# Latent attention with feed-forward layer, then selective scan with routed adapters

A Trainium2 kernel in Tile, and a series of changes to it. Each change is traced through the code, then its result is given.

The first layer normalizes `x`, runs latent attention and a gated feed-forward block over half the tokens at a time, and interleaves the two through Python generators such as `gate_up` and `down`, which `go` advances a few steps at a time. The second layer works batch by batch over 128 scan steps (`total = B * PER`), and the table `at`, filled by `put`, says which convolution, projection, routing and output pieces are issued at each step. Most matrix products land in PSUM tiles of tag `mm`, which has three slots in `psmm`; ScalarE, VectorE and GpSimd process the results, and `dt` and `du` pass through DRAM tiles to be respread over partitions. Tile supplies the semaphores and slot waits, while `tc.manual_schedule()` keeps each engine's instructions in the order the code writes them. The pools in `l0` are closed before `act` opens in their space.

## The kernel

This version passes the check below.

~~~python
from contextlib import ExitStack
from functools import partial
import concourse.bass as bass
import concourse.tile as tile
from concourse import mybir
from concourse._compat import with_exitstack
F16 = mybir.dt.float16
F32 = mybir.dt.float32
F32R = mybir.dt.float32r
AF = mybir.ActivationFunctionType
ALU = mybir.AluOpType
AX = mybir.AxisListType
PSUM = bass.MemoryType.PSUM
DRAM = bass.MemoryType.DRAM
P = 128
B, S, D = 4, 256, 512
T = B * S
NTB = T // P
HC = D // P
NH, KVL, QL = 32, 4, 12
M = 1792
MC = M // P
DIN, NST, KC, RK = 1024, 16, 4, 32
DC = DIN // P
NE, LR = 8, 16
NG = 4
NB = P // NG
LN_EPS = 1e-5
RMS_EPS = 1e-6
C_ID, C_REP, C_MK, C_MQ, C_REV, C_BLK, C_END = 0, 128, 256, 260, 264, 280, 344
V_CW, V_CB, V_DB, V_AL, V_D, V_END = 0, 4, 5, 6, 22, 23
@with_exitstack
def block_kernel(
    ctx: ExitStack,
    tc: tile.TileContext,
    x_d: bass.AP,
    cst_d: bass.AP,
    wlat_d: bass.AP,
    wqk_d: bass.AP,
    blat_d: bass.AP,
    wvt_d: bass.AP,
    wo_d: bass.AP,
    bo_d: bass.AP,
    wgu_d: bass.AP,
    wd_d: bass.AP,
    inx_d: bass.AP,
    inz_d: bass.AP,
    vec_d: bass.AP,
    xp_d: bass.AP,
    dtw_d: bass.AP,
    lnw_d: bass.AP,
    ow_d: bass.AP,
    base_d: bass.AP,
    rl_d: bass.AP,
    lb_d: bass.AP,
    out_d: bass.AP,
):
    nc = tc.nc
    mm = nc.tensor.matmul
    ctx.enter_context(tc.manual_schedule())
    keep = ctx.enter_context(tc.tile_pool(name="keep", bufs=1))
    x = keep.tile([P, NTB, D], F32, name="x")
    cst = keep.tile([P, C_END], F32, name="cst")
    def load_block(tb, eng):
        eng.dma_start(x[:, tb, :], x_d[tb * P : (tb + 1) * P, :])
    load_block(0, nc.scalar)
    nc.sync.dma_start(cst, cst_d)
    load_block(1, nc.scalar)
    load_block(2, nc.sync)
    load_block(3, nc.sync)
    ident = cst[:, C_ID : C_ID + P]
    rep = cst[:, C_REP : C_REP + P]
    eps = keep.tile([P, 3], F32, name="eps")
    nc.vector.memset(eps[:, 0:1], LN_EPS)
    nc.vector.memset(eps[:, 1:2], RMS_EPS)
    nc.vector.memset(eps[:, 2:3], -1.0)
    l0 = ctx.enter_context(ExitStack())
    psmm = ctx.enter_context(tc.tile_pool(name="psmm", bufs=3, space=PSUM))
    ps0 = ExitStack()
    pssc = ps0.enter_context(tc.tile_pool(name="pssc", bufs=2, space=PSUM))
    psav = ps0.enter_context(tc.tile_pool(name="psav", bufs=1, space=PSUM))
    att = ExitStack()
    ap1 = att.enter_context(tc.tile_pool(name="att", bufs=1, side="right"))
    wlat = ap1.tile([P, HC, QL + P], F32, name="wlat")
    nc.sync.dma_start(wlat, wlat_d)
    wqk = ap1.tile([QL, 1 + 2 * P], F32, name="wqk")
    nc.sync.dma_start(wqk, wqk_d)
    blat = ap1.tile([P, 3], F32, name="blat")
    nc.sync.dma_start(blat, blat_d)
    mat = l0.enter_context(tc.tile_pool(name="mat", bufs=1))
    m_att = mat.tile([P, 2, D], F32, name="m_att")
    live = {}
    fold = ExitStack()
    make = fold.enter_context(tc.tile_pool(name="fold", bufs=1))
    bo = mat.tile([1, D + P], F32, name="bo")
    idh = ident.rearrange("p (g h r) -> p g h r", g=4, h=4)
    zq = make.tile([P, 4, 4 + P], F32, name="zq")
    nc.gpsimd.memset(zq, 0.0)
    zs = make.tile([40, 4, P], F32, name="zs")
    nc.gpsimd.memset(zs, 0.0)
    zz = make.tile([40, S], F32, name="zz")
    nc.gpsimd.memset(zz, 0.0)
    selq = ap1.tile([P, 4, 4 + P], F32R, name="selq")
    selk = ap1.tile([40, 4, P], F32R, name="selk")
    ks = ap1.tile([40, S], F32R, name="ks")
    mask = ap1.tile([P, 8], F32, name="mask")
    zk = ap1.tile([P, NTB, 56], F32, name="zk")
    nc.gpsimd.memset(zk, 0.0)
    mpl2 = []
    for i in range(2):
        t = ap1.tile([P, 2, 4, 32], F32, name=f"mpl{i}")
        nc.gpsimd.memset(t, 0.0)
        mpl2.append(t)
    def selections():
        zh = zq[:, :, 4:].rearrange("p g (h r) -> p g h r", h=4)
        for r in (0, 8):
            nc.gpsimd.tensor_copy(zh[:, :, :, r : r + 4], idh[:, :, :, 0:4])
        nc.gpsimd.tensor_copy(selq, zq)
        for h4 in range(4):
            for k in range(2):
                nc.gpsimd.tensor_copy(
                    zs[32 * k : 32 * k + 8, h4, 32 * h4 + 8 * k : 32 * h4 + 8 * k + 8].rearrange(
                        "p (a r) -> p a r", a=2
                    ),
                    ident[32 * k : 32 * k + 8, 32 * k : 32 * k + 4].unsqueeze(1)
                    .to_broadcast([8, 2, 4]),
                )
            nc.gpsimd.tensor_copy(
                zs[0:8, h4, 32 * h4 + 16 : 32 * h4 + 24], ident[0:8, 4:5].to_broadcast([8, 8])
            )
        nc.gpsimd.tensor_copy(selk, zs)
        nc.gpsimd.tensor_copy(ks, zz)
    def masks():
        nc.vector.tensor_reduce(
            mask, ident.rearrange("p (h r) -> p r h", h=4)[:, 16:24, :], AX.X, ALU.add
        )
        nc.vector.tensor_scalar_mul(mask, mask, -1.0)
    def fold_load():
        live["wvt"] = ffn.tile([P, 4, P], F32, tag="g", name="wvt", bufs=2)
        nc.sync.dma_start(live["wvt"], wvt_d)
        live["wo"] = ap1.tile([P, 4, D], F32, tag="pe", name="wo", bufs=2)
        nc.sync.dma_start(live["wo"], wo_d)
        nc.sync.dma_start(bo, bo_d)
    def fold_att(hf):
        wvt, wo = live["wvt"], live["wo"]
        pm = psmm.tile([P, D], F32, tag="mm", name="pm")
        for c in range(2):
            mm(pm, lhsT=wvt[:, 2 * hf + c, :], rhs=wo[:, 2 * hf + c, :],
               start=(c == 0), stop=(c == 1 and hf == 1))
        if hf == 0:
            mm(pm, lhsT=bo[:, D : D + P], rhs=bo[:, 0:D], start=False, stop=True)
        nc.scalar.copy(m_att[:, hf, :], pm)
    tok = {}
    def ln_begin(th):
        tok[th] = (
            ap1.tile([P, HC, 512], F32, tag="pe", name="xnT", bufs=2),
            tuple(ffn.tile([P, HC, 512], F32R, tag=f"x{n}", name=f"x{n}") for n in ("hi", "lo")),
            ap1.tile([P, 4, 2], F32, tag="ln_mv", name="mv"),
            ap1.tile([P, 4], F32, tag="ln_rs", name="rs"),
        )
    def ln_stats(th, i):
        mv = tok[th][2]
        st = ap1.tile([P, 6], F32, tag="ln_st", name="st", bufs=2)
        nc.vector.bn_stats(st, x[:, 4 * th + i, :])
        nc.vector.bn_aggr(mv[:, i, :], st)
    def ln_root(th, i, n):
        mv, rs = tok[th][2:]
        nc.scalar.activation(rs[:, i : i + n], mv[:, i : i + n, 1], AF.Sqrt, bias=eps[:, 0:1])
    def ln_scale(th, i, n):
        mv, rs = tok[th][2:]
        nc.vector.reciprocal(rs[:, i : i + n], rs[:, i : i + n])
        for k in range(i, i + n):
            xn = ap1.tile([P, D], F32, tag="ln_xn", name="xn", bufs=2)
            nc.vector.tensor_scalar(
                xn, x[:, 4 * th + k, :], mv[:, k, 0:1], rs[:, k : k + 1], ALU.subtract, ALU.mult
            )
            tok[th, k] = xn
    def ln_turn(th, i):
        xnT, (hi, lo) = tok[th][:2]
        pt = psmm.tile([P, HC, P], F32, tag="mm", name="pt")
        for hc in range(HC):
            nc.tensor.transpose(pt[:, hc, :], tok[th, i][:, hc * P : (hc + 1) * P], ident)
        w = slice(i * P, (i + 1) * P)
        nc.scalar.copy(hi[:, :, w], pt)
        nc.scalar.copy(xnT[:, :, w], pt)
        tok[th, i] = pt
    def ln_rest(th, i):
        hi, lo = tok[th][1]
        w = slice(i * P, (i + 1) * P)
        nc.vector.tensor_tensor(lo[:, :, w], tok[th, i], hi[:, :, w].bitcast(F32), ALU.subtract)
    qs, kms = {}, {}
    def latents(b):
        xnT = tok[b // 2][0][:, :, b % 2 * S : (b % 2 + 1) * S]
        pl = psmm.tile([P, 2, S], F32, tag="mm", name="pl")
        for hc in range(HC):
            mm(pl[:8, 0, :], lhsT=wlat[:, hc, QL : QL + 8], rhs=xnT[:, hc, :],
               start=(hc == 0), stop=(hc == HC - 1))
        kT = ap1.tile([8, S], F32, tag="kT", name="kT")
        nc.scalar.activation(kT, pl[:8, 0, :], AF.Identity, bias=blat[0:8, 2:3])
        nc.scalar.copy(ks[0:8, :], kT)
        nc.vector.tensor_tensor(ks[32:40, :], kT, ks[0:8, :].bitcast(F32), ALU.subtract)
        yield
        pc = psmm.tile([P, 2, S], F32, tag="mm", name="pc")
        for hc in range(HC):
            mm(pc[:QL, 0, :], lhsT=wlat[:, hc, 0:QL], rhs=xnT[:, hc, :],
               start=(hc == 0), stop=(hc == HC - 1))
        cq = ap1.tile([P, 512], F32, tag="rd", name="cq")[:QL, 0:S]
        nc.scalar.activation(cq, pc[:QL, 0, :], AF.Identity, bias=wqk[:, 0:1])
        yield
        km = ap1.tile([P, 4, S], F32R, tag="km", name="km", bufs=2)
        for h in range(2):
            p = psmm.tile([P, 2, S], F32, tag="mm", name="pkm")
            for i in range(2):
                mm(p[:, i, :], lhsT=selk[:, 2 * h + i, :], rhs=ks, start=True, stop=True)
            (nc.scalar.copy if h else nc.vector.tensor_copy)(km[:, 2 * h : 2 * h + 2, :], p)
        kms[b] = km
        yield
        pq = psmm.tile([P, 2, S], F32, tag="mm", name="pq")
        q8 = ap1.tile([P, 2, S], F32, tag="q8", name="q8")
        for hf in range(2):
            mm(pq[:, hf, :], lhsT=wqk[:, 1 + hf * P : 1 + (hf + 1) * P], rhs=cq,
               start=True, stop=True)
        for hf in range(2):
            nc.vector.tensor_scalar(
                q8[:, hf, :], pq[:, hf, :], blat[:, hf : hf + 1], 1.0 / KVL**0.5,
                ALU.add, ALU.mult,
            )
        part = [ap1.tile([P, 2, S], F32R, tag=f"q{n}", name=f"q{n}") for n in ("hi", "lo")]
        nc.scalar.copy(part[0], q8)
        nc.vector.tensor_tensor(part[1], q8, part[0].bitcast(F32), ALU.subtract)
        yield
        pz = psmm.tile([P, 2, 8], F32, tag="mm", name="pz")
        for i in range(2):
            nc.tensor.transpose(pz[:, i, :], kT[:, i * P : (i + 1) * P], ident[0:8, 0:8])
        nc.vector.tensor_copy(zk[:, 2 * b : 2 * b + 2, 24:32], pz)
        yield
        qg = ap1.tile([P, 4, 2, S], F32R, tag="qg", name="qg", bufs=2)
        qs[b] = qg
        for gq in range(4):
            p = psmm.tile([P, 2, S], F32, tag="mm", name="pqg")
            for hf in range(2):
                for k in range(2):
                    mm(p[:, hf, :], lhsT=selq[:, gq, 4 - 4 * k : 4 - 4 * k + P],
                       rhs=part[k][:, hf, :], start=(k == 0), stop=(k == 1))
            (nc.scalar.copy if gq % 2 else nc.vector.tensor_copy)(qg[:, gq], p)
            yield
    def scores_max(b, j):
        gq, hf, qb = j // 4, j // 2 % 2, j % 2
        sc = pssc.tile([P, 2, 512], F32, tag="sc", name="sc")
        for hp in range(2):
            mm(sc[:, hp, :], lhsT=qs[b][:, gq, hf, qb * P : (qb + 1) * P],
               rhs=kms[b][:, 2 * hp : 2 * hp + 2, :], start=True, stop=True)
        nc.vector.tensor_reduce(
            mpl2[b % 2][:, qb, :, 16 + 2 * gq + hf].rearrange("p (a i) -> p a i", a=2),
            sc.rearrange("p a (i k) -> p a i k", i=2), AX.X, ALU.max,
        )
    def put_max(b):
        pm = psmm.tile([P, S], F32, tag="mm", name="pmT")
        for qb in range(2):
            nc.tensor.transpose(
                pm[:, qb * P : (qb + 1) * P], mpl2[b % 2][:, qb].rearrange("p h r -> p (h r)"),
                ident,
            )
        for gq in range(4):
            for hf in range(2):
                g = 2 * gq + hf
                q = qs[b][:, gq, hf, :]
                nc.vector.scalar_tensor_tensor(
                    q, pm, mask[:, g : g + 1], q.bitcast(F32), ALU.mult, ALU.add
                )
    avs, pes = {}, {}
    def attend(b, k, t):
        c, h4 = k // 4, k % 4
        if t == 0:
            pes[b, k] = ap1.tile([P, 4, 512], F32, tag="pe", name="pe", bufs=2)
        sc = pssc.tile([P, 2, 512], F32, tag="sc", name="scT")
        for j in range(2):
            mm(sc[:, j, :], lhsT=kms[b][:, h4, c * P : (c + 1) * P], rhs=qs[b][:, 2 * t + j],
               start=True, stop=True)
        nc.scalar.activation(pes[b, k][:, 2 * t : 2 * t + 2, :], sc, AF.Exp)
    def weigh(b, k):
        c, h4 = k // 4, k % 4
        if k == 0:
            avs[b] = psav.tile([P, 2, S], F32, tag="av", name="av")
        for gq in range(4):
            mm(avs[b][32 * gq : 32 * gq + 32].rearrange("p a b -> p (a b)"),
               lhsT=zk[:, 2 * b + c, 24 - 8 * h4 : 56 - 8 * h4], rhs=pes[b, k][:, gq, :],
               start=(c == 0 and h4 == 0), stop=(c == 1 and h4 == 3))
    def normalize(b, ff):
        o8 = ap1.tile([P, 2, S], F32, tag="q8", name="o8")
        nc.scalar.copy(o8, avs[b])
        go(ff, 3)
        pd = psmm.tile([P, 2, S], F32, tag="mm", name="pden")
        mm(pd.rearrange("p a b -> p (a b)"), lhsT=rep, rhs=o8.rearrange("p a b -> p (a b)"),
           start=True, stop=True)
        rd = ap1.tile([P, 2, S], F32, tag="rd", name="rd")
        for i in range(2):
            w = slice(i * P, (i + 1) * P)
            nc.vector.reciprocal(rd[:, :, w], pd[:, :, w])
            nc.vector.tensor_tensor(
                o8ns[b // 2][:, :, b % 2 * S + i * P : b % 2 * S + (i + 1) * P],
                o8[:, :, w], rd[:, :, w], ALU.mult,
            )
            if i == 0:
                go(ff, 1)
    o8ns, hids, wgus = {}, {}, {}
    NW = 2 * MC
    def load_w(i):
        if i < 2 * NW:
            t = ffn.tile([P, HC, P], F32R, tag="wgu", name="wgu", bufs=5)
            nc.gpsimd.dma_start(t, wgu_d[i % NW // 2, :, i % 2])
            wgus[i] = t
    def gate_up(th):
        hi, lo = hids[th]
        xs = tok[th][1]
        for m in range(MC):
            for k in range(2):
                i = th * NW + 2 * m + k
                load_w(i + 4)
                if th == 0 and k == 0 and m % 2 == 1:
                    nc.gpsimd.dma_start(wd[:, m - 1 : m + 1, :], wd_d[:, m - 1 : m + 1, :])
                ps = psmm.tile([P, 512], F32, tag="mm", name="pg" if k == 0 else "pu")
                for hc in range(HC):
                    for j in range(2):
                        mm(ps, lhsT=wgus[i][:, hc, :], rhs=xs[j][:, hc, :],
                           start=(hc == 0 and j == 0), stop=(hc == HC - 1 and j == 1))
                    if hc < HC - 1:
                        yield
                if k == 0:
                    g = ffn.tile([P, 512], F32, tag="g", name="g", bufs=2)
                    nc.scalar.activation(g, ps, AF.Silu)
                else:
                    nc.vector.tensor_tensor(g, g, ps, ALU.mult)
                    nc.gpsimd.tensor_copy(hi[:, m, :], g)
                    nc.vector.tensor_tensor(lo[:, m, :], g, hi[:, m, :].bitcast(F32), ALU.subtract)
                yield
    def down(th, i):
        tb = 4 * th + i
        po = psmm.tile([P, D], F32, tag="mm", name="po")
        for hf in range(2):
            mm(po, lhsT=o8ns[th][:, hf, i * P : (i + 1) * P], rhs=m_att[:, hf, :],
               start=(hf == 0), stop=False)
        yield
        for m in range(MC):
            for j in range(2):
                mm(po, lhsT=hids[th][j][:, m, i * P : (i + 1) * P], rhs=wd[:, m, :],
                   start=False, stop=(m == MC - 1 and j == 1))
            if m < MC - 1 or th:
                yield
        nc.vector.tensor_tensor(x[:, tb, :], x[:, tb, :], po, ALU.add)
        yield
    def go(gen, n=1000):
        for _ in range(n):
            if next(gen, 1) == 1:
                break
    def hidden(th):
        o8ns[th] = hid.tile([P, 2, 512], F32, tag="o8n", name="o8n")
        hids[th] = tuple(
            hid.tile([P, MC, 512], F32R, tag=f"h{n}", name=f"h{n}") for n in ("hi", "lo")
        )
    def attention(b, ff, after, first, step, side=()):
        put_max(b)
        go(ff, first)
        side = list(side)
        for k in range(8):
            attend(b, k, 0)
            go(ff, 1)
            attend(b, k, 1)
            go(ff, 1)
            if after:
                scores_max(b + 1, 2 * k)
            if k:
                weigh(b, k - 1)
            if after:
                scores_max(b + 1, 2 * k + 1)
            go(ff, step - 2)
            if side:
                f, *args = side.pop(0)
                f(*args)
        go(ff, 1)
        weigh(b, 7)
        go(ff, 1)
        normalize(b, ff)
    ffn = att.enter_context(tc.tile_pool(name="ffn", bufs=1, side="right"))
    nc.scalar.preload_act_table_set("sqrt_and_others")
    selections()
    fold.close()
    for i in range(4):
        load_w(i)
    ln_begin(0)
    for i in range(2):
        ln_stats(0, i)
        ln_root(0, i, 1)
    for i in range(4):
        ln_scale(0, i, 1)
        ln_turn(0, i)
        if i < 2:
            ln_stats(0, i + 2)
            ln_root(0, i + 2, 1)
        if i:
            ln_rest(0, i - 1)
    ln_rest(0, 3)
    fold_load()
    for tb in range(4, NTB):
        load_block(tb, nc.sync)
    hid = l0.enter_context(tc.tile_pool(name="hid", bufs=1))
    wd = hid.tile([P, MC, D], F32R, name="wd")
    hidden(0)
    ff = gate_up(0)
    masks()
    first, second = latents(0), latents(1)
    for _ in range(9):
        go(first, 1)
        go(ff, 1)
    for j in range(16):
        scores_max(0, j)
        if j in (4, 8):
            fold_att(j // 8)
            go(ff, 1)
        else:
            go(ff, 2 if j % 3 else 1)
        if j % 2 == 1:
            go(second, 1)
    go(second)
    attention(0, ff, True, 8, 4)
    attention(1, ff, False, 8, 2, [(ln_begin, 1)] + [(ln_stats, 1, i) for i in range(4)]
              + [(ln_root, 1, 0, 4), (ln_scale, 1, 0, 2)])
    go(ff)
    ff = (0 for i in range(4) for _ in down(0, i))
    go(ff, 4)
    for i in range(4):
        ln_turn(1, i)
        go(ff, 2)
        if i == 1:
            ln_scale(1, 2, 2)
        ln_rest(1, i)
        go(ff, 1)
    first, second = latents(2), latents(3)
    for _ in range(9):
        go(first, 1)
        go(ff, 1)
    for j in range(16):
        scores_max(2, j)
        go(ff, 2)
        if j % 2 == 1:
            go(second, 1)
    go(second)
    go(ff)
    hidden(1)
    ff = gate_up(1)
    attention(2, ff, True, 10, 4)
    attention(3, ff, False, 10, 4)
    go(ff)
    att.close()
    ps0.close()
    w1 = ctx.enter_context(tc.tile_pool(name="w1", bufs=1, side="right"))
    psx = ctx.enter_context(tc.tile_pool(name="psx", bufs=1, space=PSUM))
    psy = ctx.enter_context(tc.tile_pool(name="psy", bufs=1, space=PSUM))
    psb = ctx.enter_context(tc.tile_pool(name="psb", bufs=1, space=PSUM))
    scr = ctx.enter_context(tc.tile_pool(name="scr", bufs=4, space=DRAM))
    HALF = DC // 2
    NP = DC // 2
    NU = NST // NG
    PER = DC * NU
    xns, xcs, nrms, dts, szs, crows = {}, {}, {}, {}, {}, {}
    def weights(d, c0):
        t = w1.tile([P, 2, HC, P], F32, tag="w_in", name="w_in", bufs=3)
        nc.sync.dma_start(t, d[:, c0 : c0 + 2])
        return t
    w_of = {}
    w_of["x", 0, 0] = weights(inx_d, 0)
    vec = w1.tile([P, DC, V_END], F32, name="vec")
    nc.sync.dma_start(vec, vec_d)
    w_of["x", 0, 1] = weights(inx_d, 2)
    xpw = w1.tile([P, DC, 64], F32, name="xpw")
    nc.sync.dma_start(xpw, xp_d)
    lnw = w1.tile([64, 1], F32, name="lnw")
    nc.sync.dma_start(lnw, lnw_d)
    dtw = w1.tile([RK, DIN], F32, name="dtw")
    nc.sync.dma_start(dtw, dtw_d)
    w_of["x", 0, 2] = weights(inx_d, 4)
    al = w1.tile([P, DC, NG, NST], F32, tag="u", name="al")
    for n in range(NG):
        for k in range(NG):
            nc.sync.dma_start(
                al[n * NB : (n + 1) * NB, :, k, :],
                vec_d[k * NB : (k + 1) * NB, :, V_AL : V_AL + NST],
            )
    aneg = w1.tile([P, DC, NG, NU], F32, name="aneg")
    stack = w1.tile([P, NB], F32, name="stack")
    bcsel = w1.tile([64, 2, NU, P], F32, name="bcsel")
    nc.vector.tensor_copy(
        bcsel.rearrange("p k g (n j) -> p (k g n) j", n=NG),
        ident[0:64, RK : RK + 2 * NST].unsqueeze(2).to_broadcast([64, 2 * NST, NB]),
    )
    nc.vector.tensor_reduce(stack, ident.rearrange("p (n j) -> p j n", n=NG), AX.X, ALU.add)
    dgs = w1.tile([P, DC, P], F32, name="dgs")
    pads = []
    for i in range(2):
        t = w1.tile([P, 2, KC - 1 + S], F32, name=f"pad{i}")
        nc.gpsimd.memset(t[:, :, 0 : KC - 1], 0.0)
        pads.append(t)
    decay = []
    def decay_tile(pool):
        t = pool.tile([P, NG, S], F32, name=f"decay{len(decay)}")
        nc.gpsimd.memset(t[:, :, 0:1], 0.0)
        decay.append(t)
    decay_tile(w1)
    decay_tile(w1)
    ysum = psy.tile([P, S], F32, name="ysum")
    brow = [psb.tile([P, 2, S], F32, name=f"brow{i}") for i in range(2)]
    def odd(b):
        return act if b % 2 else w1
    def exp_set():
        nc.scalar.preload_act_table_set("natural_log_exp_and_others")
    def norm_stats(b):
        mv = w1.tile([P, 2, 2], F32, tag="mv1", name="mv1", bufs=2)
        for i in range(2):
            st = w1.tile([P, 6], F32, tag="st1", name="st1", bufs=2)
            nc.vector.bn_stats(st, x[:, 2 * b + i, :])
            nc.vector.bn_aggr(mv[:, i, :], st)
        rs = w1.tile([P, 2], F32, tag="rsn", name="rsn", bufs=2)
        nc.scalar.activation(rs, mv[:, :, 1], AF.Sqrt, bias=eps[:, 0:1])
        exp_set()
        live["ln", b] = mv, rs
    def norm_scale(b):
        mv, rs = live["ln", b]
        nc.vector.reciprocal(rs, rs)
        sh = w1.tile([P, 2], F32, tag="sh1", name="sh1", bufs=2)
        nc.vector.scalar_tensor_tensor(sh, mv[:, :, 0], -1.0, rs, ALU.mult, ALU.mult)
        out = []
        for i in range(2):
            t = w1.tile([P, D], F32, tag="xnt", name="xnt", bufs=2)
            nc.scalar.activation(t, x[:, 2 * b + i, :], AF.Identity, bias=sh[:, i : i + 1],
                                 scale=rs[:, i : i + 1])
            out.append(t)
        live["xnt", b] = out
    def norm_turn(b, i):
        pt = psmm.tile([P, HC, P], F32, tag="mm", name="pt")
        for hc in range(HC):
            nc.tensor.transpose(pt[:, hc, :], live["xnt", b][i][:, hc * P : (hc + 1) * P], ident)
        live["pt", b, i] = pt
    def norm_copy(b, i):
        if i == 0:
            xns[b] = odd(b).tile([P, HC, S], F32, tag="xn1T", name="xn1T")
        nc.scalar.copy(xns[b][:, :, i * P : (i + 1) * P], live["pt", b, i])
    def px_mm(b, p, i):
        if i == 0:
            live["px", b, p] = psmm.tile([P, 2, S], F32, tag="mm", name="px")
        w, px = w_of["x", b, p], live["px", b, p]
        for hc in range(HC):
            mm(px[:, i, :], lhsT=w[:, i, hc, :], rhs=xns[b][:, hc, :],
               start=(hc == 0), stop=(hc == HC - 1))
    def conv_in(b, p):
        px = live["px", b, p]
        nc.scalar.copy(pads[p % 2][:, :, KC - 1 :], px)
        for i in range(2):
            v = vec[:, 2 * p + i, :]
            nc.scalar.activation(px[:, i, :], px[:, i, :], AF.Identity, bias=v[:, V_CB : V_CB + 1],
                                 scale=v[:, V_CW + KC - 1 : V_CW + KC])
    def conv_taps(b, p):
        if p == 0:
            xcs[b] = (act if b % 3 else w1).tile([P, DC, S], F32, tag=f"xc{b % 3}", name="xc")
        px = live["px", b, p]
        for k in range(KC - 1):
            for i in range(2):
                nc.vector.scalar_tensor_tensor(
                    px[:, i, :] if k < KC - 2 else xcs[b][:, 2 * p + i, :],
                    pads[p % 2][:, i, k : k + S],
                    vec[:, 2 * p + i, V_CW + k : V_CW + k + 1],
                    px[:, i, :], ALU.mult, ALU.add,
                )
    def conv_silu(b, z=None):
        nc.scalar.activation(xcs[b], xcs[b], AF.Silu)
        if z is not None:
            gate_silu(*z)
        else:
            exp_set()
    def pp_mm(b, h):
        if h == 0:
            live["pp"] = psmm.tile([P, 2, S], F32, tag="mm", name="pp")
        for c in range(h * HALF, (h + 1) * HALF):
            mm(live["pp"][:64, 0, :], lhsT=xpw[:, c, :], rhs=xcs[b][:, c, :],
               start=(c == 0), stop=(c == DC - 1))
    def pp_square(b):
        pp = live["pp"]
        sq = w1.tile([64, S], F32, tag="sq", name="sq")
        nc.scalar.activation(sq, pp[:64, 0, :], AF.Square)
        mm(pp[:64, 1, :], lhsT=cst[:64, C_BLK : C_BLK + 64], rhs=sq, start=True, stop=True)
        live["rs"] = w1.tile([64, S], F32, tag="sq", name="rs1")
        nc.scalar.activation(live["rs"], pp[:64, 1, :], AF.Sqrt, bias=eps[:64, 1:2])
        exp_set()
    def pp_norm(b):
        rs = live["rs"]
        nc.vector.reciprocal(rs, rs)
        nrms[b] = w1.tile([64, S], F32, tag="nrm", name="nrm")
        nc.vector.scalar_tensor_tensor(
            nrms[b], live["pp"][:64, 0, :], lnw[:, 0:1], rs, ALU.mult, ALU.mult
        )
    def b_rows(b, i):
        for g in (2 * i, 2 * i + 1):
            mm(brow[i][:, g % 2, :], lhsT=bcsel[:, 0, g, :], rhs=nrms[b], start=True, stop=True)
    def c_rows(b, i):
        pc = psmm.tile([P, 2, S], F32, tag="mm", name="pcr")
        for j in range(2):
            mm(pc[:, j, :], lhsT=bcsel[:, 1, 2 * i + j, :], rhs=nrms[b], start=True, stop=True)
        if i == 0:
            crows[b] = odd(b).tile([P, NU, S], F32, tag="cr", name="cr")
        nc.scalar.copy(crows[b][:, 2 * i : 2 * i + 2, :], pc)
    def step_in(b, h, q):
        if q == 0:
            dts[b, h] = odd(h).tile([P, HALF, S], F32, tag="dt", name="dt")
            live["u"] = w1.tile([P, HALF, S], F32, tag="u", name="u")
        pd = psmm.tile([P, 2, S], F32, tag="mm", name="pdt")
        for i in range(2):
            c = h * HALF + 2 * q + i
            mm(pd[:, i, :], lhsT=dtw[:, c * P : (c + 1) * P], rhs=nrms[b][0:RK, :],
               start=True, stop=True)
        for i in range(2):
            j = 2 * q + i
            db = vec[:, h * HALF + j, V_DB : V_DB + 1]
            nc.scalar.activation(live["u"][:, j, :], pd[:, i, :], AF.Abs, bias=db)
            nc.scalar.activation(dts[b, h][:, j, :], pd[:, i, :], AF.Relu, bias=db)
    def step_exp(b, h, q=slice(0, 4)):
        if q.start == 0:
            live["lw"] = w1.tile([P, HALF, S], F32, tag="lw", name="lw")
            live["e"] = w1.tile([P, HALF, S], F32, tag="e", name="e")
        u, w, e = (live[n][:, q, :] for n in ("u", "lw", "e"))
        nc.scalar.activation(u, u, AF.Exp, scale=-1.0)
        nc.scalar.activation(w, u, AF.Identity, bias=1.0)
        nc.scalar.activation(e, w, AF.Identity, bias=eps[:, 2:3])
        nc.scalar.activation(w, w, AF.Ln)
    def step_out(b, h, q, k):
        s = slice(2 * q, 2 * q + 2)
        e, dt = live["e"][:, s, :], dts[b, h][:, s, :]
        if k == 0:
            nc.gpsimd.tensor_tensor(e, live["u"][:, s, :], e, ALU.subtract)
        elif k == 1:
            nc.gpsimd.tensor_tensor(e, e, live["lw"][:, s, :], ALU.add)
        else:
            nc.gpsimd.tensor_tensor(dt, dt, e, ALU.add)
            send("dt", b, 2 * h + q, dt)
    def step_x(b, p):
        du = w1.tile([P, 2, S], F32, tag="xnt", name="du", bufs=2)
        q = 2 * (p % (NP // 2))
        nc.gpsimd.tensor_tensor(
            du, dts[b, p // (NP // 2)][:, q : q + 2, :], xcs[b][:, 2 * p : 2 * p + 2, :], ALU.mult
        )
        send("du", b, p, du)
    def send(n, b, p, t):
        live[n, b, p] = scr.tile([2, P, S], F32, tag=n, name=f"{n}d")
        nc.sync.dma_start(live[n, b, p].rearrange("c p t -> p c t"), t)
    def spread(n, b, c):
        t = w1.tile([P, NG, S], F32, tag=f"{n}s", name=f"{n}s", bufs=2)
        src = live[n, b, c // 2][c % 2].rearrange("(k j) t -> j k t", k=NG)
        for i in range(NG):
            nc.sync.dma_start(t[i * NB : (i + 1) * NB], src)
        live[n + "s", b, c] = t
    def pz_mm(b, p, i):
        if i == 0:
            live["pz", b, p] = psmm.tile([P, 2, S], F32, tag="mm", name="pz1")
        w, pz = w_of["z", b, p], live["pz", b, p]
        for hc in range(HC):
            mm(pz[:, i, :], lhsT=w[:, i, hc, :], rhs=xns[b][:, hc, :],
               start=(hc == 0), stop=(hc == HC - 1))
    def gate_silu(b, *ps, back=True):
        for p in ps:
            szs[b, p] = act.tile([P, 2, S], F32, tag="sz", name="sz", bufs=4)
            nc.scalar.activation(szs[b, p], live["pz", b, p], AF.Silu)
        if back:
            exp_set()
    def decays(u):
        b, c, g = u // PER, u % PER // NU, u % NU
        da = decay[u % len(decay)]
        for k in range(NG):
            nc.scalar.activation(da[:, k, 1:], live["dts", b, c][:, k, 1:], AF.Exp,
                                 scale=aneg[:, c, k, g : g + 1])
    def scan_in(u):
        b, c, g = u // PER, u % PER // NU, u % NU
        bx = psx.tile([P, NG, S], F32, tag="bx", name="bx")
        nc.vector.tensor_tensor(
            bx, brow[g // 2][:, g % 2, :].unsqueeze(1).to_broadcast([P, NG, S]), live["dus", b, c], ALU.mult
        )
        live["bx"] = bx
    def scan(u, parts=1):
        b, c, g = u // PER, u % PER // NU, u % NU
        da, bx = decay[u % len(decay)], live["bx"]
        h = act.tile([P, NG, S], F32, tag="h", name="h", bufs=2)
        hc = act.tile([P, NG, S], F32, tag="hc", name="hc", bufs=3)
        for k in range(parts):
            n = slice(k * NG // parts, (k + 1) * NG // parts)
            nc.vector.tensor_tensor_scan(
                h[:, n].rearrange("p n t -> p (n t)"), da[:, n].rearrange("p n t -> p (n t)"),
                bx[:, n].rearrange("p n t -> p (n t)"), 0.0, ALU.mult, ALU.add,
            )
            nc.gpsimd.tensor_tensor(
                hc[:, n], h[:, n],
                crows[b][:, g, :].unsqueeze(1).to_broadcast([P, NG // parts, S]), ALU.mult,
            )
        live["hc", u] = hc
    def states_sum(u):
        b, c, g = u // PER, u % PER // NU, u % NU
        hc = live.pop(("hc", u))
        if g == 0:
            mm(ysum, lhsT=dgs[:, c, :], rhs=xcs[b][:, c, :], start=True, stop=False)
        for k in range(NG):
            mm(ysum[k * NB : (k + 1) * NB, :], lhsT=stack, rhs=hc[:, k, :],
               start=False, stop=(g == NU - 1))
    def close_chunk(b, c):
        nc.vector.tensor_tensor(
            xcs[b][:, c, :], ysum, szs[b, c // 2][:, c % 2, :], ALU.mult
        )
    def router(b, i):
        if i == 0:
            live["ml"] = act.tile([P, 2, NE + P], F32, tag="ml", name="ml")
        pr = psmm.tile([P, NE + P], F32, tag="mm", name="pr")
        for hc in range(HC):
            mm(pr, lhsT=xns[b][:, hc, i * P : (i + 1) * P], rhs=rl[:, hc, :],
               start=(hc == 0), stop=(hc == HC - 1))
        nc.scalar.copy(live["ml"][:, i, :], pr)
    m1 = w1.tile([P, 2], F32, name="m1")
    b2 = w1.tile([P, 2], F32, name="b2")
    ex = w1.tile([P, 2, NE], F32, name="ex")
    sel2 = w1.tile([P, 2, NE], F32, name="sel2")
    rev = cst[:, C_REV : C_REV + 2 * NE].rearrange("p (i e) -> p i e", e=NE)
    def over(v):
        return v.unsqueeze(2).to_broadcast([P, 2, NE])
    def first_of(out, tmp, val, top):
        nc.vector.tensor_reduce(top, val, AX.X, ALU.max)
        nc.vector.tensor_tensor(tmp, val, over(top), ALU.is_equal)
        nc.vector.tensor_tensor(tmp, tmp, rev, ALU.mult)
        nc.vector.tensor_reduce(m1, tmp, AX.X, ALU.max)
        nc.vector.tensor_tensor(out, tmp, over(m1), ALU.is_equal)
    def route_exp(b):
        lg = live["ml"][:, :, 0:NE]
        nc.vector.tensor_reduce(m1, lg, AX.X, ALU.max)
        nc.vector.tensor_tensor(ex, lg, over(m1), ALU.subtract)
        nc.scalar.activation(ex, ex, AF.Exp)
    def route(b):
        w = psx.tile([P, NG, S], F32, tag="bx", name="w")
        m2 = w[:, 0, 0:2]
        sel, best, tmp = (
            w[:, k, 0 : 2 * NE].rearrange("p (i e) -> p i e", e=NE) for k in (1, 2, 3)
        )
        first_of(sel, sel, ex, m2)
        nc.vector.scalar_tensor_tensor(best, sel, -4.0, ex, ALU.mult, ALU.add)
        first_of(sel2, tmp, best, b2)
        nc.vector.tensor_tensor(sel, sel, sel2, ALU.add)
        nc.vector.tensor_tensor(sel, sel, ex, ALU.mult)
        nc.vector.tensor_tensor(m2, m2, b2, ALU.add)
        nc.vector.reciprocal(b2, m2)
        nc.vector.scalar_tensor_tensor(sel, sel, 2.0, over(b2), ALU.mult, ALU.mult)
        mid = act.tile([P, 2, NE, LR], F32, tag="mid", name="mid")
        for i in range(2):
            nc.vector.tensor_tensor(
                mid[:, i], live["ml"][:, i, NE:].rearrange("p (e r) -> p e r", r=LR),
                sel[:, i, :].unsqueeze(2).to_broadcast([P, NE, LR]), ALU.mult,
            )
        live["mid"] = mid
    def expert_turn(b):
        pt = psmm.tile([P, S], F32, tag="mm", name="pt1")
        for i in range(2):
            nc.tensor.transpose(
                pt[:, i * P : (i + 1) * P], live["mid"][:, i].rearrange("p e r -> p (e r)"), ident
            )
        live["mt"] = act.tile([P, S], F32, tag="mt", name="mt")
        nc.scalar.copy(live["mt"], pt)
    def dense(b, i, k):
        if k == 0:
            live["po", b, i] = psmm.tile([P, D], F32, tag="mm", name="po1")
        for hc in (2 * k, 2 * k + 1):
            mm(live["po", b, i], lhsT=xns[b][:, hc, i * P : (i + 1) * P], rhs=bw[:, hc, :],
               start=(hc == 0), stop=False)
    def expert_out(b, i):
        mm(live["po", b, i], lhsT=live["mt"][:, i * P : (i + 1) * P], rhs=lb,
           start=False, stop=False)
    def out_mm(b, i, c):
        mm(live["po", b, i], lhsT=xcs[b][:, c, i * P : (i + 1) * P], rhs=ow[:, c, :],
           start=False, stop=(c == DC - 1))
    def out_x(b, i):
        tb = 2 * b + i
        nc.vector.tensor_tensor(x[:, tb, :], x[:, tb, :], live.pop(("po", b, i)), ALU.add)
        nc.sync.dma_start(out_d[tb * P : (tb + 1) * P, :], x[:, tb, :])
    def load_x(b, p):
        w_of["x", b, p] = weights(inx_d, 2 * p)
    def load_z(b, p):
        w_of["z", b, p] = weights(inz_d, 2 * p)
    norm_stats(0)
    ff = (0 for i in range(4) for _ in down(1, i))
    go(ff, 10)
    norm_scale(0)
    for i in range(2):
        norm_turn(0, i)
        norm_copy(0, i)
    go(ff, 3)
    for p in range(NP):
        for i in range(2):
            px_mm(0, p, i)
        conv_in(0, p)
        conv_taps(0, p)
        if p == 0:
            load_x(0, 3)
            for c in range(DC):
                nc.gpsimd.tensor_scalar(
                    dgs[:, c, :], ident, vec[:, c, V_D : V_D + 1], 1.0, ALU.mult, ALU.mult
                )
        elif p < 3:
            load_z(0, p - 1)
            go(ff, 4 - p)
    conv_silu(0)
    go(ff, 14)
    for n in range(NG):
        w = slice(n * NB, (n + 1) * NB)
        nc.scalar.activation(
            aneg[w], al[w].rearrange("p c k (g n) -> p c k g n", n=NG)[:, :, :, :, n], AF.Exp
        )
    nc.gpsimd.tensor_scalar(aneg, aneg, -1.0, 1.0, ALU.mult, ALU.mult)
    pp_mm(0, 0)
    pp_mm(0, 1)
    pp_square(0)
    pp_norm(0)
    go(ff, 11)
    for q in range(2):
        step_in(0, 0, q)
        step_exp(0, 0, slice(2 * q, 2 * q + 2))
        for k in range(3):
            step_out(0, 0, q, k)
        step_x(0, q)
        spread("dt", 0, q)
        spread("du", 0, q)
    b_rows(0, 0)
    c_rows(0, 0)
    go(ff, 4 * (MC + 2) - 44)
    b_rows(0, 1)
    c_rows(0, 1)
    scan_in(0)
    l0.close()
    act = ctx.enter_context(tc.tile_pool(name="act", bufs=1))
    decay_tile(act)
    bw = act.tile([P, HC, D], F32, name="bw")
    rl = act.tile([P, HC, NE + P], F32, name="rl")
    lb = act.tile([P, D], F32, name="lb")
    ow = act.tile([P, DC, D], F32, name="ow")
    nc.sync.dma_start(rl, rl_d)
    nc.sync.dma_start(bw, base_d)
    nc.sync.dma_start(lb, lb_d)
    nc.sync.dma_start(ow, ow_d)
    at = {}
    def put(b, s, f, *a):
        at.setdefault(b * PER + s, []).append((f, a))
    for b in range(B):
        nxt = b + 1
        if b:
            put(b, 0, b_rows, b, 1)
            put(b, 0, spread, "du", b, 1)
            for c in range(DC):
                put(b, c // 2, out_mm, b - 1, 1, c)
            put(b, 5, out_x, b - 1, 1)
            put(b, 4, dense, b - 1, 0, 0)
            put(b, 5, dense, b - 1, 0, 1)
            put(b, 5, expert_out, b - 1, 0)
            for c in range(DC):
                put(b, 6 + c, out_mm, b - 1, 0, c)
            put(b, 15, out_x, b - 1, 0)
        else:
            for p in range(2):
                for i in range(2):
                    put(b, 2 * p + i, pz_mm, b, p, i)
        if b == 0 or nxt == B:
            put(b, 0 if b else 4, gate_silu, b, 0, 1)
        else:
            put(b, 0, partial(gate_silu, back=False), b, 0, 1)
        put(b, 1, step_in, b, 1, 0)
        put(b, 2, step_in, b, 1, 1)
        put(b, 3, step_exp, b, 1)
        for q in range(2):
            for k in range(3):
                put(b, 5 + 3 * q + k, step_out, b, 1, q, k)
        for p in (2, 3):
            put(b, 3 * p + 2, step_x, b, p)
        for c in range(2, DC):
            put(b, 4 * c - 6, spread, "dt", b, c)
            put(b, 4 * c - 4, spread, "du", b, c)
        put(b, 10, load_z, b, 2)
        put(b, 12, load_z, b, 3)
        for p, at_i, at_g in ((2, (14, 15), 16), (3, (19, 21), 23)):
            for i in range(2):
                put(b, at_i[i], pz_mm, b, p, i)
            if p == 3 or nxt == B:
                put(b, at_g, gate_silu, b, p)
        if nxt < B:
            put(b, 0, norm_stats, nxt)
            put(b, 2, norm_scale, nxt)
            put(b, 3, norm_turn, nxt, 0)
            put(b, 4, norm_copy, nxt, 0)
            put(b, 4, norm_turn, nxt, 1)
            put(b, 5, norm_copy, nxt, 1)
            for p in range(NP):
                put(b, 2 * p, load_x, nxt, p)
                for i in range(2):
                    put(b, 6 + 2 * p + i, px_mm, nxt, p, i)
                put(b, 8 + 2 * p, conv_in, nxt, p)
                put(b, 9 + 2 * p, conv_taps, nxt, p)
            put(b, 16, conv_silu, nxt, (b, 2))
            put(b, 17, pp_mm, nxt, 0)
            put(b, 18, pp_mm, nxt, 1)
            put(b, 19, pp_square, nxt)
            put(b, 20, pp_norm, nxt)
            put(b, 21, step_in, nxt, 0, 0)
            put(b, 22, step_in, nxt, 0, 1)
            put(b, 22, c_rows, nxt, 0)
            put(b, 23, step_exp, nxt, 0)
            put(b, 23, c_rows, nxt, 1)
            for q in range(2):
                for k in range(3):
                    put(b, 24 + 3 * q + k, step_out, nxt, 0, q, k)
            put(b, 27, step_x, nxt, 0)
            put(b, 27, spread, "dt", nxt, 0)
            put(b, 29, spread, "du", nxt, 0)
            put(b, 30, step_x, nxt, 1)
            put(b, 30, b_rows, nxt, 0)
            put(b, 31, spread, "dt", nxt, 1)
            put(b, 23, load_z, nxt, 0)
            put(b, 25, load_z, nxt, 1)
            for k, u in enumerate((27, 28, 29, 31)):
                put(b, u, pz_mm, nxt, k // 2, k % 2)
            put(b, 16, router, b, 0)
            put(b, 20, router, b, 1)
            put(b, 22, route_exp, b)
            put(b, 23, route, b)
            put(b, 24, expert_turn, b)
            put(b, 25, dense, b, 1, 0)
            put(b, 26, dense, b, 1, 1)
            put(b, 27, expert_out, b, 1)
        else:
            put(b, 6, router, b, 0)
            put(b, 7, router, b, 1)
            put(b, 9, route_exp, b)
            put(b, 10, route, b)
            put(b, 12, expert_turn, b)
            put(b, 17, dense, b, 0, 0)
            put(b, 18, dense, b, 0, 1)
            put(b, 18, expert_out, b, 0)
            put(b, 20, dense, b, 1, 0)
            put(b, 21, dense, b, 1, 1)
            put(b, 21, expert_out, b, 1)
    total = B * PER
    late = []
    decays(0)
    decays(1)
    for u in range(total + 2):
        if u + 2 < total:
            decays(u + 2)
        for f, a in at.get(u, ()):
            f(*a)
        if u < total:
            if u:
                scan_in(u)
        last = u - 2
        if last >= 0 and last % NU == NU - 1:
            c = last % PER // NU
            close_chunk(last // PER, c)
            if last // PER == B - 1:
                late.append(c)
        if u < total:
            scan(u, 1 if u < total - 1 else 4)
            if u == 0:
                go(ff)
        if late and u >= total - PER + 22:
            c = late.pop(0)
            for i in range(2):
                out_mm(B - 1, i, c)
        if 1 <= u <= total:
            states_sum(u - 1)
    for i in range(2):
        for c in late:
            out_mm(B - 1, i, c)
        out_x(B - 1, i)
def _layout(i):
    import numpy as np
    def f32(shape):
        return np.zeros(shape, np.float32)
    def chunked(w, n=P):
        return w.reshape(-1, n, w.shape[1]).transpose(1, 0, 2)
    row = np.arange(P)
    hh, r, h4 = row // 8, row % 8, (row // 8) % 4
    cst = f32((P, C_END))
    cst[:, C_ID : C_ID + P] = np.eye(P)
    cst[:, C_REP : C_REP + P] = (r[:, None] == 4) & (hh[:, None] == hh[None, :])
    mask = h4[:, None] == np.arange(4)[None, :]
    cst[:, C_MK : C_MK + 4] = mask
    cst[:, C_MQ : C_MQ + 4] = np.where(r[:, None] == 4, -1.0, 1.0) * mask
    cst[:, C_REV : C_REV + 2 * NE] = np.tile(np.arange(NE, 0, -1), 2)[None, :]
    for a, z in ((0, RK), (RK, RK + NST), (RK + NST, RK + 2 * NST)):
        cst[a:z, C_BLK + a : C_BLK + z] = 1.0 / (z - a)
    wlat = f32((D, QL + P))
    wlat[:, :QL] = i["L0_attn_Wq_d"]
    wqk = f32((QL, 1 + 2 * P))
    wqk[:, 0] = i["L0_attn_bq_d"]
    blat = f32((P, 3))
    w4 = i["L0_attn_W_qk"].reshape(QL, 2, 16, KVL)
    b4 = i["L0_attn_b_qk"].reshape(2, 16, KVL)
    for k in range(KVL):
        wlat[:, QL + k :: 8] = i["L0_attn_Wkv_d"][:, k : k + 1]
        wqk[:, 1 + k :: 8] = w4[:, :, :, k].reshape(QL, 32)
        blat[k::8, 0:2] = b4[:, :, k].T
        blat[k::8, 2] = i["L0_attn_bkv_d"][k]
    blat[4::8, 2] = 1.0
    blat[5::8, 2] = 1.0
    wvt = f32((NH, 16, 16, 8))
    wv = i["L0_attn_Wv_u"].reshape(KVL, NH, 16)
    for h in range(NH):
        wvt[h, :, h % 16, :KVL] = wv[:, h, :].T
        wvt[h, :, h % 16, KVL] = i["L0_attn_bv_u"][h * 16 : (h + 1) * 16]
    bo = f32((1, D + P))
    bo[0, :D] = i["L0_attn_bo"]
    bo[0, D + 5] = 1.0
    wgu = np.stack([i["L0_ffn_W_gate"], i["L0_ffn_W_up"]])
    wgu = wgu.reshape(2, MC, P, HC, P).transpose(1, 4, 0, 3, 2)
    w_in = i["L1_attn_in_proj_w"].reshape(HC, P, 2, DC, P).transpose(2, 1, 3, 0, 4)
    vec = np.concatenate(
        [i["L1_attn_conv_w"], i["L1_attn_conv_b"][:, None], i["L1_attn_dt_bias"][:, None],
         i["L1_attn_A_log"], i["L1_attn_D_param"][:, None]], axis=1,
    )
    lora_a = i["L1_ffn_lora_A"].transpose(1, 0, 2).reshape(D, NE * LR)
    return {
        "x": i["L0_attn_x"].reshape(T, D),
        "cst": cst,
        "wlat": chunked(wlat),
        "wqk": wqk,
        "blat": blat,
        "wvt": wvt.reshape(4, P, P).transpose(1, 0, 2),
        "wo": chunked(i["L0_attn_Wo"]),
        "bo": bo,
        "wgu": wgu,
        "wd": chunked(i["L0_ffn_W_down"].T),
        "inx": w_in[0],
        "inz": w_in[1],
        "vec": chunked(vec),
        "xp": chunked(i["L1_attn_x_proj_w"].T),
        "dtw": i["L1_attn_dt_proj_w"].T,
        "lnw": np.concatenate(
            [i["L1_attn_dt_ln_w"], i["L1_attn_B_ln_w"], i["L1_attn_C_ln_w"]]
        )[:, None],
        "ow": chunked(i["L1_attn_out_proj_w"].T),
        "base": chunked(i["L1_ffn_base_W"].T),
        "rl": chunked(np.concatenate([i["L1_ffn_router_W"].T, lora_a], axis=1)),
        "lb": i["L1_ffn_lora_B"].reshape(NE * LR, D),
    }
def kernel(**inputs):
    import numpy as np
    import concourse.bacc as bacc
    from concourse.bass_utils import run_bass_kernel_spmd
    laid = _layout({k: np.asarray(v) for k, v in inputs.items()})
    nc = bacc.Bacc("TRN2", target_bir_lowering=False, num_devices=1)
    arrays, args = {}, []
    for name, a in laid.items():
        a = np.ascontiguousarray(a)
        arrays[f"in_{name}"] = a
        args.append(
            nc.dram_tensor(f"in_{name}", a.shape, mybir.dt.from_np(a.dtype), kind="ExternalInput").ap()
        )
    args.append(nc.dram_tensor("out_0", (T, D), F32, kind="ExternalOutput").ap())
    with tile.TileContext(nc) as tc:
        block_kernel(tc, *args)
    r = run_bass_kernel_spmd(nc, [arrays], core_ids=[0])
    return r.results[0]["out_0"].reshape(B, S, D)
~~~

## The check

Each version is built for the chip and then run in the instruction-level simulator with its race detector on. The run must end, and the outputs must be finite and agree with the reference within bounds. A version can fail by a data race (a PSUM bank conflict among them), a semaphore race, a deadlock, NaN or inf, wrong values, a read of memory that it has not written, or a refusal by the build. The simulator fills memory that was never written with NaN and refuses most reads of bytes that still belong to an earlier tile. Tile gives a tile its slot at its first write; tiles of one tag take their slots in the order in which the code first writes them, while other ready work may be reordered; a deadlock over slots is found when the kernel is built.

## Change 1, to the kernel above

~~~diff
--- before.py
+++ after.py
@@ -712,19 +712,20 @@
         )
     def router(b, i):
         if i == 0:
-            live["ml"] = act.tile([P, 2, NE + P], F32, tag="ml", name="ml")
+            live["ml"] = act.tile([P, NR, NE + P], F32, tag="ml", name="ml")
         pr = psmm.tile([P, NE + P], F32, tag="mm", name="pr")
         for hc in range(HC):
-            mm(pr, lhsT=xns[b][:, hc, i * P : (i + 1) * P], rhs=rl[:, hc, :],
+            mm(pr, lhsT=xns[b + i // 2][:, hc, i % 2 * P : (i % 2 + 1) * P], rhs=rl[:, hc, :],
                start=(hc == 0), stop=(hc == HC - 1))
         nc.scalar.copy(live["ml"][:, i, :], pr)
-    m1 = w1.tile([P, 2], F32, name="m1")
-    b2 = w1.tile([P, 2], F32, name="b2")
-    ex = w1.tile([P, 2, NE], F32, name="ex")
-    sel2 = w1.tile([P, 2, NE], F32, name="sel2")
-    rev = cst[:, C_REV : C_REV + 2 * NE].rearrange("p (i e) -> p i e", e=NE)
+    NR = 4
+    m1 = w1.tile([P, NR], F32, name="m1")
+    b2 = w1.tile([P, NR], F32, name="b2")
+    ex = w1.tile([P, NR, NE], F32, name="ex")
+    sel2 = w1.tile([P, NR, NE], F32, name="sel2")
+    rev = cst[:, C_REV : C_REV + NE].unsqueeze(1).to_broadcast([P, NR, NE])
     def over(v):
-        return v.unsqueeze(2).to_broadcast([P, 2, NE])
+        return v.unsqueeze(2).to_broadcast([P, NR, NE])
     def first_of(out, tmp, val, top):
         nc.vector.tensor_reduce(top, val, AX.X, ALU.max)
         nc.vector.tensor_tensor(tmp, val, over(top), ALU.is_equal)
@@ -738,9 +739,9 @@
         nc.scalar.activation(ex, ex, AF.Exp)
     def route(b):
         w = psx.tile([P, NG, S], F32, tag="bx", name="w")
-        m2 = w[:, 0, 0:2]
+        m2 = w[:, 0, 0:NR]
         sel, best, tmp = (
-            w[:, k, 0 : 2 * NE].rearrange("p (i e) -> p i e", e=NE) for k in (1, 2, 3)
+            w[:, k, 0 : NR * NE].rearrange("p (i e) -> p i e", e=NE) for k in (1, 2, 3)
         )
         first_of(sel, sel, ex, m2)
         nc.vector.scalar_tensor_tensor(best, sel, -4.0, ex, ALU.mult, ALU.add)
@@ -750,18 +751,19 @@
         nc.vector.tensor_tensor(m2, m2, b2, ALU.add)
         nc.vector.reciprocal(b2, m2)
         nc.vector.scalar_tensor_tensor(sel, sel, 2.0, over(b2), ALU.mult, ALU.mult)
-        mid = act.tile([P, 2, NE, LR], F32, tag="mid", name="mid")
-        for i in range(2):
-            nc.vector.tensor_tensor(
-                mid[:, i], live["ml"][:, i, NE:].rearrange("p (e r) -> p e r", r=LR),
-                sel[:, i, :].unsqueeze(2).to_broadcast([P, NE, LR]), ALU.mult,
-            )
-        live["mid"] = mid
+        for n in range(2):
+            mid = act.tile([P, 2, NE, LR], F32, tag="mid", name="mid", bufs=2)
+            for i in (2 * n, 2 * n + 1):
+                nc.vector.tensor_tensor(
+                    mid[:, i % 2], live["ml"][:, i, NE:].rearrange("p (e r) -> p e r", r=LR),
+                    sel[:, i, :].unsqueeze(2).to_broadcast([P, NE, LR]), ALU.mult,
+                )
+            live["mid", b + n] = mid
     def expert_turn(b):
         pt = psmm.tile([P, S], F32, tag="mm", name="pt1")
         for i in range(2):
             nc.tensor.transpose(
-                pt[:, i * P : (i + 1) * P], live["mid"][:, i].rearrange("p e r -> p (e r)"), ident
+                pt[:, i * P : (i + 1) * P], live["mid", b][:, i].rearrange("p e r -> p (e r)"), ident
             )
         live["mt"] = act.tile([P, S], F32, tag="mt", name="mt")
         nc.scalar.copy(live["mt"], pt)
~~~

The change widens the router tiles to four token blocks, so that one `route` covers two batches and leaves two `mid` tiles keyed by batch. Two things are to be checked: whether all `NR` slices of `live["ml"]` are written before `route_exp` and `route` read them, and whether `live["mid", b]` still holds batch `b`'s values when `expert_turn` reads it.

`router` writes `live["ml"]` through `nc.scalar.copy(live["ml"][:, i, :], pr)`, one slice per call. The table puts it only with `i` 0 and 1: at steps 16 and 20, or 6 and 7 in the last batch. With `NR = 4`, slices 2 and 3, 2 × 136 × 4 = 1088 bytes per partition, have no writer. `route_exp(0)` at u = 22 takes `lg = live["ml"][:, :, 0:NE]`, and its first `tensor_reduce` reads all four slices. `act` opened after `l0.close()`, so `ml` lies in space that the pools of `l0` held, and the unwritten slices still carry an earlier tile's bytes. The simulator refuses that read.

`live["mid", b]` is set by `route(b)` with `n = 0`, from slices 0 and 1, one or two steps before `expert_turn(b)` reads it. The copy left under `b + 1` is not read: `route(b + 1)`, where there is one, replaces it first. All reductions run along `AX.X` within one slice, so the stray slices reach no value that is used later, but the simulator refuses the read all the same.

Verdict: it reads memory that it has not written, or goes out of bounds.

Result: the version read memory that it had not written, or went out of bounds.

~~~text
RuntimeError: Attempt to read data for sbuf tensor ml_3095 (id: 326) accessed memory that's potentially conflicting with
  - hlo_1508 (line 359, id: 152)
~~~

## Change 2, to the kernel above

~~~diff
--- before.py
+++ after.py
@@ -1,5 +1,4 @@
 from contextlib import ExitStack
-from functools import partial
 import concourse.bass as bass
 import concourse.tile as tile
 from concourse import mybir
@@ -663,12 +662,11 @@
         for hc in range(HC):
             mm(pz[:, i, :], lhsT=w[:, i, hc, :], rhs=xns[b][:, hc, :],
                start=(hc == 0), stop=(hc == HC - 1))
-    def gate_silu(b, *ps, back=True):
+    def gate_silu(b, *ps):
         for p in ps:
             szs[b, p] = act.tile([P, 2, S], F32, tag="sz", name="sz", bufs=4)
             nc.scalar.activation(szs[b, p], live["pz", b, p], AF.Silu)
-        if back:
-            exp_set()
+        exp_set()
     def decays(u):
         b, c, g = u // PER, u % PER // NU, u % NU
         da = decay[u % len(decay)]
@@ -866,10 +864,7 @@
             for p in range(2):
                 for i in range(2):
                     put(b, 2 * p + i, pz_mm, b, p, i)
-        if b == 0 or nxt == B:
-            put(b, 0 if b else 4, gate_silu, b, 0, 1)
-        else:
-            put(b, 0, partial(gate_silu, back=False), b, 0, 1)
+        put(b, 0 if b else 4, gate_silu, b, 0, 1)
         put(b, 1, step_in, b, 1, 0)
         put(b, 2, step_in, b, 1, 1)
         put(b, 3, step_exp, b, 1)
@@ -889,7 +884,7 @@
             if p == 3 or nxt == B:
                 put(b, at_g, gate_silu, b, p)
         if nxt < B:
-            put(b, 0, norm_stats, nxt)
+            put(b, 1, norm_stats, nxt)
             put(b, 2, norm_scale, nxt)
             put(b, 3, norm_turn, nxt, 0)
             put(b, 4, norm_copy, nxt, 0)
~~~

The change removes the `back` option and the `partial` import, so `gate_silu` always ends with `exp_set()`, and moves `norm_stats(nxt)` from step 0 to step 1. Two things are to be checked: whether `norm_stats` writes `mv` and `rs` before `norm_scale` reads them, and whether every activation after `gate_silu` and `norm_stats` runs with a table set that holds its function.

`norm_stats(nxt)` at step 1 writes `mv` with `bn_aggr` and `rs` with the Sqrt activation, then stores both in `live["ln", b]`. `norm_scale(nxt)` stays at step 2 and takes that pair, so its `reciprocal` and its reads of `mv` come one step later in the code, and Tile makes them wait for the writers. Both tags have `bufs=2`, and the `x` blocks of batch `nxt` are complete: the last add into `x[:, 7, :]` comes with `go(ff)` at u = 0.

`0 if b else 4` gives step 4 for batch 0 and step 0 for the others, the steps used before. Batches 1 and 2 now run `exp_set()` straight after their two Silu activations; `norm_stats` runs Sqrt and its own `exp_set()` one step on. `decays` and `step_exp` therefore find `natural_log_exp_and_others`, which holds both exp and ln. The Abs, Relu and Identity between them are filler in that set too. `back=False` had one caller, now gone, and `partial` had no other use.

Verdict: it passes the check.

Result: the version passed the check.

## Change 3, to the kernel above

~~~diff
--- before.py
+++ after.py
@@ -513,6 +513,9 @@
         return act if b % 2 else w1
     def exp_set():
         nc.scalar.preload_act_table_set("natural_log_exp_and_others")
+    def inv_root(out, v, e):
+        nc.scalar.activation(out, v, AF.Ln, bias=e)
+        nc.scalar.activation(out, out, AF.Exp, scale=-0.5)
     def norm_stats(b):
         mv = w1.tile([P, 2, 2], F32, tag="mv1", name="mv1", bufs=2)
         for i in range(2):
@@ -520,12 +523,10 @@
             nc.vector.bn_stats(st, x[:, 2 * b + i, :])
             nc.vector.bn_aggr(mv[:, i, :], st)
         rs = w1.tile([P, 2], F32, tag="rsn", name="rsn", bufs=2)
-        nc.scalar.activation(rs, mv[:, :, 1], AF.Sqrt, bias=eps[:, 0:1])
-        exp_set()
+        inv_root(rs, mv[:, :, 1], eps[:, 0:1])
         live["ln", b] = mv, rs
     def norm_scale(b):
         mv, rs = live["ln", b]
-        nc.vector.reciprocal(rs, rs)
         sh = w1.tile([P, 2], F32, tag="sh1", name="sh1", bufs=2)
         nc.vector.scalar_tensor_tensor(sh, mv[:, :, 0], -1.0, rs, ALU.mult, ALU.mult)
         out = []
@@ -553,6 +554,8 @@
                start=(hc == 0), stop=(hc == HC - 1))
     def conv_in(b, p):
         px = live["px", b, p]
+        if p == 0:
+            xcs[b] = (act if b % 3 else w1).tile([P, DC, S], F32, tag=f"xc{b % 3}", name="xc")
         nc.scalar.copy(pads[p % 2][:, :, KC - 1 :], px)
         for i in range(2):
             v = vec[:, 2 * p + i, :]
~~~

The change computes the layer-1 norm's inverse root with Ln and Exp in `inv_root`, dropping the Sqrt and reciprocal, and adds an `xcs[b]` tile request in `conv_in` beside the one in `conv_taps`. Two things are to be checked: whether every access to `xcs[b]` uses a tile that is written and obtains a slot, and whether `rs` holds the inverse root when `norm_scale` reads it.

`conv_in(b, 0)` asks for an `xc` tile and stores it in `xcs[b]`, but writes nothing to it; its activations go to `pads` and `px`. Tile gives a slot at the first write, so this tile never takes one. `conv_taps(b, 0)` follows, directly in the prologue and one step later (9 after 8) in the table, and rebinds `xcs[b]` to a second tile, which its `k = 2` taps write. Nothing touches `xcs[nxt]` in between: `conv_silu`, `pp_mm` and `step_x` come at step 16 or later. For batch 0 the expression picks `w1`, so `act`, not yet defined, is not evaluated.

`inv_root` writes ln(var + 1e-5) into `rs`, then exp(-0.5 · `rs`) in place, which is (var + 1e-5)^(-1/2). `norm_scale` no longer inverts it and uses it as `scale` and in `sh`, which is -mean · `rs`. Ln and Exp share `natural_log_exp_and_others`. After the Silu with `back=False`, a load is put before every activation that needs one.

Verdict: it passes the check.

Result: the version passed the check.

## Change 4, on top of change 3

~~~diff
--- before.py
+++ after.py
@@ -1,5 +1,4 @@
 from contextlib import ExitStack
-from functools import partial
 import concourse.bass as bass
 import concourse.tile as tile
 from concourse import mybir
@@ -81,8 +80,9 @@
     psav = ps0.enter_context(tc.tile_pool(name="psav", bufs=1, space=PSUM))
     att = ExitStack()
     ap1 = att.enter_context(tc.tile_pool(name="att", bufs=1, side="right"))
-    wlat = ap1.tile([P, HC, QL + P], F32, name="wlat")
-    nc.sync.dma_start(wlat, wlat_d)
+    wlat = ap1.tile([P, HC, 40], F32, name="wlat")
+    nc.sync.dma_start(wlat[:, :, 0:32], wlat_d[:, :, 0:32])
+    nc.sync.dma_start(wlat[:, :, 32:40], wlat_d[:, :, QL : QL + 8])
     wqk = ap1.tile([QL, 1 + 2 * P], F32, name="wqk")
     nc.sync.dma_start(wqk, wqk_d)
     blat = ap1.tile([P, 3], F32, name="blat")
@@ -193,19 +193,15 @@
         xnT = tok[b // 2][0][:, :, b % 2 * S : (b % 2 + 1) * S]
         pl = psmm.tile([P, 2, S], F32, tag="mm", name="pl")
         for hc in range(HC):
-            mm(pl[:8, 0, :], lhsT=wlat[:, hc, QL : QL + 8], rhs=xnT[:, hc, :],
+            mm(pl[:40, 0, :], lhsT=wlat[:, hc, :], rhs=xnT[:, hc, :],
                start=(hc == 0), stop=(hc == HC - 1))
         kT = ap1.tile([8, S], F32, tag="kT", name="kT")
-        nc.scalar.activation(kT, pl[:8, 0, :], AF.Identity, bias=blat[0:8, 2:3])
+        nc.scalar.activation(kT, pl[32:40, 0, :], AF.Identity, bias=blat[32:40, 2:3])
         nc.scalar.copy(ks[0:8, :], kT)
         nc.vector.tensor_tensor(ks[32:40, :], kT, ks[0:8, :].bitcast(F32), ALU.subtract)
+        cq = ap1.tile([P, 512], F32, tag="rd", name="cq")[:QL, 0:S]
+        nc.scalar.activation(cq, pl[:QL, 0, :], AF.Identity, bias=wqk[:, 0:1])
         yield
-        pc = psmm.tile([P, 2, S], F32, tag="mm", name="pc")
-        for hc in range(HC):
-            mm(pc[:QL, 0, :], lhsT=wlat[:, hc, 0:QL], rhs=xnT[:, hc, :],
-               start=(hc == 0), stop=(hc == HC - 1))
-        cq = ap1.tile([P, 512], F32, tag="rd", name="cq")[:QL, 0:S]
-        nc.scalar.activation(cq, pc[:QL, 0, :], AF.Identity, bias=wqk[:, 0:1])
         yield
         km = ap1.tile([P, 4, S], F32R, tag="km", name="km", bufs=2)
         for h in range(2):
@@ -328,11 +324,12 @@
                         yield
                 if k == 0:
                     g = ffn.tile([P, 512], F32, tag="g", name="g", bufs=2)
-                    nc.scalar.activation(g, ps, AF.Silu)
+                    nc.scalar.activation(g, ps, AF.Tanh, scale=0.5)
+                    nc.vector.scalar_tensor_tensor(g, g, 1.0, ps, ALU.add, ALU.mult)
                 else:
-                    nc.vector.tensor_tensor(g, g, ps, ALU.mult)
-                    nc.gpsimd.tensor_copy(hi[:, m, :], g)
-                    nc.vector.tensor_tensor(lo[:, m, :], g, hi[:, m, :].bitcast(F32), ALU.subtract)
+                    nc.vector.scalar_tensor_tensor(g, g, 0.5, ps, ALU.mult, ALU.mult)
+                    nc.scalar.copy(hi[:, m, :], g)
+                    nc.gpsimd.tensor_tensor(lo[:, m, :], g, hi[:, m, :].bitcast(F32), ALU.subtract)
                 yield
     def down(th, i):
         tb = 4 * th + i
@@ -400,6 +397,7 @@
         if i:
             ln_rest(0, i - 1)
     ln_rest(0, 3)
+    nc.scalar.preload_act_table_set("exp_and_others")
     fold_load()
     for tb in range(4, NTB):
         load_block(tb, nc.sync)
@@ -505,7 +503,6 @@
         t = pool.tile([P, NG, S], F32, name=f"decay{len(decay)}")
         nc.gpsimd.memset(t[:, :, 0:1], 0.0)
         decay.append(t)
-    decay_tile(w1)
     decay_tile(w1)
     ysum = psy.tile([P, S], F32, name="ysum")
     brow = [psb.tile([P, 2, S], F32, name=f"brow{i}") for i in range(2)]
@@ -666,12 +663,11 @@
         for hc in range(HC):
             mm(pz[:, i, :], lhsT=w[:, i, hc, :], rhs=xns[b][:, hc, :],
                start=(hc == 0), stop=(hc == HC - 1))
-    def gate_silu(b, *ps, back=True):
+    def gate_silu(b, *ps):
         for p in ps:
             szs[b, p] = act.tile([P, 2, S], F32, tag="sz", name="sz", bufs=4)
             nc.scalar.activation(szs[b, p], live["pz", b, p], AF.Silu)
-        if back:
-            exp_set()
+        exp_set()
     def decays(u):
         b, c, g = u // PER, u % PER // NU, u % NU
         da = decay[u % len(decay)]
@@ -788,9 +784,10 @@
         w_of["x", b, p] = weights(inx_d, 2 * p)
     def load_z(b, p):
         w_of["z", b, p] = weights(inz_d, 2 * p)
+    exp_set()
     norm_stats(0)
     ff = (0 for i in range(4) for _ in down(1, i))
-    go(ff, 10)
+    go(ff, 6)
     norm_scale(0)
     for i in range(2):
         norm_turn(0, i)
@@ -822,7 +819,7 @@
     pp_mm(0, 1)
     pp_square(0)
     pp_norm(0)
-    go(ff, 11)
+    go(ff, 6)
     for q in range(2):
         step_in(0, 0, q)
         step_exp(0, 0, slice(2 * q, 2 * q + 2))
@@ -833,12 +830,11 @@
         spread("du", 0, q)
     b_rows(0, 0)
     c_rows(0, 0)
-    go(ff, 4 * (MC + 2) - 44)
-    b_rows(0, 1)
-    c_rows(0, 1)
+    go(ff, 4 * (MC + 2) - 35)
     scan_in(0)
     l0.close()
     act = ctx.enter_context(tc.tile_pool(name="act", bufs=1))
+    decay_tile(act)
     decay_tile(act)
     bw = act.tile([P, HC, D], F32, name="bw")
     rl = act.tile([P, HC, NE + P], F32, name="rl")
@@ -848,9 +844,11 @@
     nc.sync.dma_start(bw, base_d)
     nc.sync.dma_start(lb, lb_d)
     nc.sync.dma_start(ow, ow_d)
-    at = {}
+    at, late_at = {}, {}
     def put(b, s, f, *a):
         at.setdefault(b * PER + s, []).append((f, a))
+    def put_late(b, s, f, *a):
+        late_at.setdefault(b * PER + s, []).append((f, a))
     for b in range(B):
         nxt = b + 1
         if b:
@@ -869,10 +867,7 @@
             for p in range(2):
                 for i in range(2):
                     put(b, 2 * p + i, pz_mm, b, p, i)
-        if b == 0 or nxt == B:
-            put(b, 0 if b else 4, gate_silu, b, 0, 1)
-        else:
-            put(b, 0, partial(gate_silu, back=False), b, 0, 1)
+        put(b, 0 if b else 4, gate_silu, b, 0, 1)
         put(b, 1, step_in, b, 1, 0)
         put(b, 2, step_in, b, 1, 1)
         put(b, 3, step_exp, b, 1)
@@ -908,7 +903,7 @@
             put(b, 17, pp_mm, nxt, 0)
             put(b, 18, pp_mm, nxt, 1)
             put(b, 19, pp_square, nxt)
-            put(b, 20, pp_norm, nxt)
+            put_late(b, 20, pp_norm, nxt)
             put(b, 21, step_in, nxt, 0, 0)
             put(b, 22, step_in, nxt, 0, 1)
             put(b, 22, c_rows, nxt, 0)
@@ -951,6 +946,8 @@
     late = []
     decays(0)
     decays(1)
+    b_rows(0, 1)
+    c_rows(0, 1)
     for u in range(total + 2):
         if u + 2 < total:
             decays(u + 2)
@@ -969,6 +966,8 @@
             scan(u, 1 if u < total - 1 else 4)
             if u == 0:
                 go(ff)
+        for f, a in late_at.get(u, ()):
+            f(*a)
         if late and u >= total - PER + 22:
             c = late.pop(0)
             for i in range(2):
~~~

The change merges the latent matmuls over a 40-column `wlat`, uses Tanh in `gate_up`, moves a decay tile to `act`, redistributes the `ff` steps, and defers `pp_norm` and the second `b_rows`/`c_rows`. Two things are to be checked: whether all `down` matmuls reading `wd` and `hids` precede `l0.close()`, and whether deferred `pp_norm` frees its `psmm` slot and writes `nrms` before either is needed.

Each `down(1, i)` yields 14 + 2 = 16 times, and yield 63 of 64 follows the `m = 13` matmuls of the last block. The calls before `l0.close()` add to 6 + 3 + 3 + 2 + 14 + 6 + 29 = 63, since 4 · 16 - 35 = 29. Every matmul reading `wd` and `hids` is issued by then; only the VectorE add into `x[:, 7, :]` remains, for `go(ff)` at u = 0.

`pp` takes its `mm` slot at step 17. At step 20, `pz` of pair 3, opened at step 19, holds a second, and `router(b, 1)` takes the third, which its ScalarE copy returns. `pp_norm` now stands after `scan(u)` in that same step, and nothing before it there needs a fourth slot or reads `nrms[nxt]`. `step_in(nxt, 0, 0)` at step 21 is the first reader of `nrms[nxt]`, so it comes after the write and finds a slot. The old `nrms[b]` has its last readers at steps 0 to 2. `b_rows(0, 1)` and `c_rows(0, 1)` still precede their first use, `g = 2` at u = 2.

Verdict: it passes the check.

Result: the version passed the check.
